# A change to a kernel

A Trainium2 kernel in raw Bass. Each change is traced through the code before it is run; then its result is given, and at the end why.

## The inputs

The reference program's inputs, by name, type and shape:

~~~text
L0_attn_x: float32 [1, 2048, 256]
L0_attn_q_a_w: float32 [682, 256]
L0_attn_q_a_ln: float32 [682]
L0_attn_q_b_w: float32 [2048, 682]
L0_attn_kv_a_w: float32 [96, 256]
L0_attn_kv_a_ln: float32 [32]
L0_attn_kv_b_w: float32 [3072, 32]
L0_attn_o_w: float32 [256, 2048]
L0_ffn_gate_w: float32 [256, 32]
L0_ffn_w_gate: float32 [32, 256, 176]
L0_ffn_w_up: float32 [32, 256, 176]
L0_ffn_w_down: float32 [32, 176, 256]
L0_ffn_sw_gate: float32 [256, 352]
L0_ffn_sw_up: float32 [256, 352]
L0_ffn_sw_down: float32 [352, 256]
L0_c: float32 [1, 256]
L0_wmod: float32 [256, 1536]
~~~

## The kernel

This version passes the check below. Parts that the changes do not touch are left out, as marked.

~~~python
from contextlib import ExitStack
import numpy as np
import concourse.bass as bass
from concourse import mybir
F32 = mybir.dt.float32
F32R = mybir.dt.float32r
F16 = mybir.dt.float16
I32 = mybir.dt.int32
U32 = mybir.dt.uint32
ALU = mybir.AluOpType
ACT = mybir.ActivationFunctionType
AX = mybir.AxisListType
ds = bass.ds
P = 128
S = 2048
D = 256
T = S // P
DK = D // P
H = 16
ROPE = 64
HALF = ROPE // 2
C = 32
QK = 128
V = 128
KA = ROPE + C
KS = KA + 1
QR = 682
RT = -(-QR // P)
RL = QR - (RT - 1) * P
HC = H * C
QC = 512
E = 32
TOPK = 6
GROUPS = 4
EPG = E // GROUPS
M = 176
MH = M // 2
WIN = DK * 2 * M
WOUT = 2 * D
SLOT_TILES = S * TOPK // P + E
TILES = SLOT_TILES + 2 * T
STEPS_V = 4 * 4 + 2
SCALE = float(1.0 / np.sqrt(np.float32(QK)))
STEPS = 32
P_SCALE = 2.0 ** 14
C_SCALE = 16.0
CP = 64
class Chain:
    def __init__(self, engine, semaphore):
        self.engine, self.semaphore, self.before, self.now = engine, semaphore, 0, 0
    def __call__(self, instruction):
        instruction.then_inc(self.semaphore, 1)
        self.now += 1
        self.engine.wait_ge(self.semaphore, self.before + self.now)
    def enter(self, i, each):
        self.start, self.each = self.before + self.now, each
        self.before, self.now = self.start + i * each, 0
    def leave(self, end, unit=1):
        assert self.now == self.each * unit, (self.now, self.each, unit)
        self.before, self.now = self.start + end * self.each, 0
def program(nc, a, out):
    top = ExitStack()
    with top:
        def sb(stack, name, cols, dt=F32, parts=P):
            return stack.enter_context(nc.sbuf_tensor(name, [parts, cols], dt))
# ... lines 66 to 71 left out
        slots_dram = nc.dram_tensor("expert_rows", [SLOT_TILES * P + S, D], F32, kind="Internal").ap()
        done_dram = nc.dram_tensor("expert_out", [TILES * P, D], F32, kind="Internal").ap()
# ... lines 74 to 85 left out
def mods_and_weights(nc, a, x, ident, ones, mod, wov, hT, weff, caug, cosq, sinq, k_hi, k_lo, slots_dram, cbar):
    st = ExitStack()
    with st:
        def sb(name, cols, dt=F32):
            return st.enter_context(nc.sbuf_tensor(name, [P, cols], dt))
        def pb(name, banks=1):
            return st.enter_context(nc.psum_tensor(name, [P, 512 * banks], F32))
        def sem(name):
            return st.enter_context(nc.semaphore(name))
# ... lines 95 to 166 left out
        NLW = 9
        @block.sync
        def _(sp):
            sp.sem_inc(a_mm, 2)
            sp.dma_start(x[:, :].rearrange("p (t d) -> p t d", t=T),
                         a["x"].rearrange("(t p) d -> p t d", p=P)).then_inc(ld_x, 16)
            sp.dma_start(ccol[:, 0:DK], a["c"]).then_inc(ld_mod, 16)
            sp.dma_start(wmod.rearrange("p (k n) -> p k n", k=DK),
                         a["wmod"].rearrange("(k p) n -> p k n", p=P)).then_inc(ld_mod, 16)
            sp.dma_start(wqaT[:, :].rearrange("p (k n) -> p k n", k=DK),
                         a["wqaT"].rearrange("(k p) n -> p k n", p=P)).then_inc(ld_w, 16)
            sp.dma_start(wkvT[:, :].rearrange("p (k n) -> p k n", k=DK),
                         a["wkvT"].rearrange("(k p) n -> p k n", p=P)).then_inc(ld_w, 16)
            sp.dma_start(lnkv[:, :], a["lnkv"]).then_inc(ld_w, 16)
            sp.dma_start(cosq[0:ROPE, :], a["cos"]).then_inc(ld_w, 16)
            sp.dma_start(sinq[0:ROPE, :], a["sin"]).then_inc(ld_w, 16)
            sp.dma_start(wqa[:, 0:(RT - 1) * D].rearrange("p (k n) -> p k n", n=D),
                         a["wqa"][0:(RT - 1) * P, :].rearrange("(k p) n -> p k n", p=P)).then_inc(ld_w, 16)
            sp.dma_start(wqa[0:RL, (RT - 1) * D:RT * D], a["wqa"][(RT - 1) * P:QR, :]).then_inc(ld_w, 16)
            sp.dma_start(lnq[:, :], a["lnq"]).then_inc(ld_w, 16)
            sp.dma_start(woT, a["woT"]).then_inc(ld_w, 16)
            sp.dma_start(wv, a["wv"]).then_inc(fold_ready, 16)
            sp.wait_ge(consts, 4)
            sp.dma_start(fold[ROPE:P, :].rearrange("p (h n) -> p h n", h=H)[:, :, ROPE:KA],
                         a["wk"].rearrange("p (h n) -> p h n", h=H)).then_inc(fold_ready, 16)
            with sp.Fori(0, H // 2) as trip_no:
                h = trip_no * 2
                for u in range(2):
                    sp.wait_ge(a_mm, h + u + 1)
                    sp.dma_start(wqb[:, u * QR:(u + 1) * QR],
                                 a["wqb"][:, ds((h + u) * QR, QR)]).then_inc(ld_qb[u], 16)
        @block.gpsimd
        def _(gp):
            step = Chain(gp, pool)
            step(gp.memset(ident[:, :], 0.0))
            step(gp.affine_select(out=ident[:, :], in_=ident[:, :], compare_op=ALU.not_equal, fill=1.0,
                                  base=0, pattern=[[-1, P]], channel_multiplier=1))
            step(gp.memset(ones[:, :], 1.0))
            step(gp.memset(zeros, 0.0))
            step(gp.memset(k_hi[KA:KS, :].bitcast(F32), 1.0))
            step(gp.memset(k_lo[KA:KS, :].bitcast(F32), 0.0))
            step(gp.memset(fold[:, :], 0.0))
            step(gp.memset(caug[:, :], 0.0))
            step(gp.memset(caug[:, :].rearrange("p (t n) -> p t n", t=T)[:, :, C:C + 1], 1.0))
            step(gp.tensor_copy(fold[0:ROPE, :].rearrange("p (h n) -> p h n", h=H)[:, :, 0:ROPE],
                                ident[0:ROPE, 0:ROPE].rearrange("p (h n) -> p h n", h=1).to_broadcast([ROPE, H, ROPE])))
            gp.sem_inc(consts, 4)
            rows = slots_dram.rearrange("(n p r) d -> n p (r d)", p=P, r=2)
            with gp.Fori(0, SLOT_TILES // 2) as n:
                gp.dma_start(rows[ds(n, 1), :, :].rearrange("a p n -> (a p) n"), zeros).then_inc(zeroed, 16)
            gp.wait_ge(zeroed, 16 * (SLOT_TILES // 2))
        @block.scalar
        def _(act):
            act.wait_ge(ld_mod, 32)
            act.activation(ccol[:, DK:2 * DK], ccol[:, 0:DK], ACT.Exp, scale=-1.0).then_inc(exp_c, 1)
            act.wait_ge(var_ready, 1)
            act.activation(rstd[:, :], tmp16[:, 0:T], ACT.Sqrt).then_inc(rstd_ready, 1)
            with act.Fori(0, T // 2) as trip_no:
                t = trip_no * 2
                for u in range(2):
                    act.wait_ge(ht_mm, t + u + 3)
                    act.wait_ge(kv_mm, t + u + 1)
                    act.copy(hTb[:, u * D:(u + 1) * D], pt[u][:, 0:D]).then_inc(ht_ready, 1)
                    act.copy(hT[:, :].rearrange("p (k s) -> p k s", k=DK)[:, :, ds((t + u) * P, P)],
                             pt[u][:, 0:D].rearrange("p (k s) -> p k s", k=DK)).then_inc(ht_ready, 1)
                    act.wait_ge(kv_mm, t + u + 3)
                    for c in range(2):
                        act.activation(pw[u][:, c * 512:c * 512 + 341], pw[u][:, c * 512:c * 512 + 341], ACT.Square,
                                       accum_out=ssq[:, ds((t + u) * 3 + c, 1)])
                    act.wait_ge(kv_ready, t + u + 3)
                    act.activation(junk[:, ds((t + u) * C, C)], ckv[:, ds((t + u) * KA + ROPE, C)], ACT.Square,
                                   accum_out=ssq[:, ds((t + u) * 3 + 2, 1)]).then_inc(squares_ready, 1)
            act.wait_ge(sums_ready, 2)
            act.activation(rq[:, :], tmp16[:, 0:T], ACT.Sqrt).then_inc(roots_ready, 1)
            act.activation(rc[:, :], tmp16[:, T:2 * T], ACT.Sqrt).then_inc(roots_ready, 1)
        @block.vector
        def _(v):
# ... lines 244 to 259 left out
            var = mv[:, :].rearrange("p (t n) -> p t n", n=2)[:, :, 1]
            v.tensor_scalar(tmp16[:, 0:T], var, 1e-5, None, ALU.add).then_inc(var_ready, 1)
            for c in range(3):
                v.wait_ge(mod_mm, c + 1)
# ... lines 264 to 357 left out
        def _(pe):
# ... lines 359 to 401 left out
            with pe.Fori(0, T // 2) as trip_no:
                t = trip_no * 2
                for u in range(2):
                    pe.wait_ge(diag_ready, t + u + 1)
                    pe.wait_ge(rq_used, t + u + 1)
                    pe.matmul(pt[u][:, 0:P], ones[:, :], diag[:, u * P:(u + 1) * P], start=True,
                              stop=True).then_inc(rq_mm, 1)
            pe.wait_ge(rq_used, T + 2)
            pe.sem_inc(a_used, 2)
# ... lines 411 to 444 left out
def attention(nc, hT, weff, caug, cosq, sinq, k_hi, k_lo, ident, cbar):
    st = ExitStack()
    with st:
        def sb(name, cols, dt=F32):
            return st.enter_context(nc.sbuf_tensor(name, [P, cols], dt))
        def pb(name, cols=QC):
            return st.enter_context(nc.psum_tensor(name, [P, cols], F32))
        def sem(name):
            return st.enter_context(nc.semaphore(name))
# ... lines 454 to 487 left out
        MAXIMA = (0, 0, 0, 0, 3, 3, 0, 3, 3, 3, 3, 3, 0, 3, 3, 4, 0, 3, 3, 3, 3, 3, 3, 3, 3, 3, 3, 3, 0, 0, 0, 0)
        PROJECT = (1, 5, 11, 15)
# ... lines 490 to 504 left out
        ALONE = [("project", c) for c in range(4)] + [("max", n) for n in range(4 * T)] + [("row", c) for c in range(4)]
        def x_base(h, first=False):
            return 8 if first else 10 * h + 7
        def x_use(h, what, first=False, last=False):
            if h is None:
                return {"project": 0, "row": 4}[what[0]] + what[1]
            uses = [w for todo in beside(first, last).values() for w in todo if w[0] in ("project", "row", "turn")]
            return x_base(h, first) + uses.index(what)
        block = st.enter_context(nc.Block())
        @block.gpsimd
        def _(gp):
            gp.memset(prob_scale[:, :], float(np.log(P_SCALE))).then_inc(zero_rows, 1)
            gp.wait_ge(zero_rows, 1)
            for u in range(2):
                gp.memset(q_lo[u][KA:KS, :].bitcast(F32), 0.0).then_inc(zero_rows, 1)
                gp.wait_ge(zero_rows, u + 2)
            with gp.Fori(0, H) as h:
                for s in range(STEPS):
                    n = h * STEPS + s
                    gp.wait_ge(p_ready, n + 3)
                    gp.wait_ge(o_mm, n + 1)
                    gp.tensor_tensor(prob_lo[s % 4][:, :], prob[s % 2][:, :], prob_hi[s % 4][:, :],
                                     ALU.subtract).then_inc(lo_ready, 1)
        @block.scalar
        def _(act):
            w3 = weff[:, :].rearrange("p (k n) -> p k n", k=DK)
            def copy_wq(h, u):
                act.wait_ge(q_ready, 4 * h + 1)
                act.copy(wq[u][:, :].rearrange("p (k n) -> p k n", k=DK), w3[:, :, ds(h * KA, KA)]).then_inc(wq_ready, 1)
            def head(h, u, more=True):
                for s in range(STEPS):
                    n = h * STEPS + s
                    act.wait_ge(s_mm, n + 1)
                    act.wait_ge(lo_ready, n + 1)
                    act.wait_ge(o_mm, n + 1)
                    act.activation(prob[s % 2][:, :], p_s[s % 2][:, :], ACT.Exp, bias=prob_scale[:, :],
                                   scale=SCALE)
                    act.activation(prob_hi[s % 4][:, :], p_s[s % 2][:, :], ACT.Exp, bias=prob_scale[:, :],
                                   scale=SCALE).then_inc(p_ready, 1)
                    if s == 24 and more:
                        copy_wq(h + 2, u)
            act.preload_act_table(ACT.Exp)
            for u in range(2):
                copy_wq(u, u)
            with act.Fori(0, (H - 2) // 2) as trip_no:
                h = trip_no * 2
                for u in range(2):
                    head(h + u, u)
            for u in range(2):
                head(H - 2 + u, u, more=False)
        @block.vector
        def _(v):
            step = Chain(v, vec)
            def project(c, g, u, use):
                tok = slice(c * QC, (c + 1) * QC)
                v.wait_ge(x_mm, use + 1)
                v.wait_ge(q_ready, 4 * g + c + 5)
                step(v.tensor_tensor(q_raw[0:KA, :], p_x[0:KA, :], cosq[0:KA, tok], ALU.mult))
                step(v.tensor_tensor(rot[HALF:ROPE, :], p_x[0:HALF, :], sinq[0:HALF, tok], ALU.mult))
                v.tensor_tensor(rot[0:HALF, :], p_x[HALF:ROPE, :], sinq[HALF:ROPE, tok], ALU.mult).then_inc(x_used, 1)
                v.wait_ge(x_used, use + 2)
                step(v.tensor_tensor(q_raw[0:ROPE, :], q_raw[0:ROPE, :], rot[0:ROPE, :], ALU.add))
                step(v.tensor_copy(q_hi[u][0:KA, tok], q_raw[0:KA, :]))
                v.tensor_tensor(q_lo[u][0:KA, tok], q_raw[0:KA, :], q_hi[u][0:KA, tok].bitcast(F32),
                                ALU.subtract).then_inc(q_ready, 1)
            def maximum(n, g):
                v.wait_ge(max_mm, 64 * g + n + 1)
                v.tensor_reduce(maxes[:, n:n + 1], p_m[n % 2][:, :], AX.X, ALU.max).then_inc(max_used, 1)
                if n == 4 * T - 1:
                    v.wait_ge(max_used, 64 * g + n + 3)
                    v.tensor_reduce(maxneg[:, :], maxes[:, :].rearrange("p (t c) -> p t c", c=4), AX.X, ALU.max,
                                    negate=True).then_inc(neg_ready, 1)
                    v.wait_ge(neg_ready, g + 1)
            def row(c, u, use):
                v.wait_ge(x_mm, use + 1)
                v.tensor_copy(q_hi[u][KA:KS, c * QC:(c + 1) * QC], p_x[KA:KS, :]).then_inc(x_used, 1)
            def copy_out(half, h):
                v.wait_ge(o_mm, STEPS * h + 16 * half + 16 + 4)
                v.tensor_copy(att_t[:, :], p_o[:, :]).then_inc(o_copied, 1)
            def turn(half, h, use):
                v.wait_ge(x_mm, use + 1)
                src = p_x[:, :].rearrange("p (b s n) -> p b s n", b=4, s=2)
                r = recip[:, :].rearrange("p (b s n) -> p b s n", b=4, s=2)
                step(v.reciprocal(r, src[:, :, :, C:C + 1]))
                dst = cbar[:, half * 8 * HC:(half + 1) * 8 * HC].rearrange("p (s b n) -> p b s n", s=2, b=4)
                v.tensor_tensor(dst[:, :, :, ds(h * C, C)], src[:, :, :, 0:C], r.to_broadcast([P, 4, 2, C]),
                                ALU.mult).then_inc(x_used, 1)
                v.wait_ge(x_used, use + 2)
            def head(h, u, first=False, last=False):
                for s, todo in beside(first, last).items():
                    for what in todo:
# ... lines 596 to 604 left out
                        else:
                            turn(c, h - c, x_use(h, what, first, last))
            v.tensor_scalar(c_hi[:, :], caug[:, :], C_SCALE, None, ALU.mult).then_inc(c_ready, 1)
            v.wait_ge(c_ready, 1)
            v.scalar_tensor_tensor(out=c_lo[:, :], in0=caug[:, :], scalar=C_SCALE, in1=c_hi[:, :], op0=ALU.mult,
# ... lines 610 to 630 left out
        def _(pe):
            for s, n in ((x_used, 1), (q_ready, 5), (max_used, 2), (p_ready, 2), (lo_ready, 2), (o_mm, 4), (o_copied, 1)):
                pe.sem_inc(s, n)
            def project(c, g, u, use):
                pe.wait_ge(wq_ready, g + 1)
                pe.wait_ge(x_used, use + 1)
                for k in range(DK):
                    last = pe.matmul(p_x[0:KA, :], wq[u][:, k * KA:(k + 1) * KA],
                                     hT[:, k * S + c * QC:k * S + (c + 1) * QC], start=(k == 0), stop=(k == DK - 1))
                last.then_inc(x_mm, 1)
            def maximum(n, g, u):
                j, kc = n // 4, n % 4
                if kc == 0:
                    pe.wait_ge(q_ready, 4 * g + j // 4 + 6)
                pe.wait_ge(max_used, 64 * g + n + 1)
                pe.matmul(p_m[n % 2][:, :], q_hi[u][0:KA, j * P:(j + 1) * P], k_hi[0:KA, kc * QC:(kc + 1) * QC],
                          start=True, stop=True).then_inc(max_mm, 1)
            def row(c, g, use):
                pe.wait_ge(neg_ready, g + 1)
                pe.wait_ge(x_used, use + 1)
                for j in range(4):
                    last = pe.matmul(p_x[KA:KS, j * P:(j + 1) * P], maxneg[:, 4 * c + j:4 * c + j + 1], ident[:, :],
                                     start=True, stop=True)
                last.then_inc(x_mm, 1)
            def turn(half, h, use):
                pe.wait_ge(o_copied, 2 * h + half + 2)
                pe.wait_ge(x_used, use + 1)
                for b in range(4):
                    last = pe.transpose(p_x[:, b * P:(b + 1) * P], att_t[:, b * P:(b + 1) * P], ident[:, :])
                last.then_inc(x_mm, 1)
            def scores(s, h, u, first, between):
                half, kt = s // 16, s % 16
                n = STEPS * h + s
                if kt == 0:
                    pe.wait_ge(x_used, x_base(h, first) + 2 * half - 1)
                pe.wait_ge(p_ready, n + 1)
                keys = slice(kt * P, (kt + 1) * P)
# ... lines 668 to 675 left out
            def weigh(s, h):
# ... lines 677 to 679 left out
                if kt == 0:
                    pe.wait_ge(o_copied, 2 * h + half + 1)
                for part, (cc, pp) in enumerate(((c_hi, prob_hi[s % 4]), (c_lo, prob_hi[s % 4]),
                                              (c_hi, prob_lo[s % 4]))):
# ... lines 684 to 687 left out
                last.then_inc(o_mm, 1)
            def head(h, u, first=False, last=False):
                for s, todo in beside(first, last).items():
                    maxima = [(lambda c=c: maximum(c, h + 1, 1 - u)) for kind, c in todo if kind == "max"]
# ... lines 692 to 724 left out
def ffn(nc, a, x, ident, mod, wov, cbar, slots_dram, done_dram, out):
    outer = ExitStack()
    with outer:
        def keep(name, cols, dt=F32):
            return outer.enter_context(nc.sbuf_tensor(name, [P, cols], dt))
        hall = keep("hall", T * D)
# ... lines 731 to 733 left out
        slot = keep("slot", T * 8, U32)
        slot_out = keep("slot_out", T * 8, U32)
        tile_expert = keep("tile_expert", TILES, I32)
# ... lines 737 to 740 left out
def project_out(nc, x, ident, mod, wov, cbar, mv, rstd):
    st = ExitStack()
    with st:
        def sb(name, cols, dt=F32):
            return st.enter_context(nc.sbuf_tensor(name, [P, cols], dt))
        def sem(name):
            return st.enter_context(nc.semaphore(name))
# ... lines 748 to 752 left out
        p_t = [st.enter_context(nc.psum_tensor(f"p_t{n}", [P, HC], F32)) for n in range(2)]
        p_y = [st.enter_context(nc.psum_tensor(f"p_y{n}", [P, D], F32)) for n in range(2)]
# ... lines 755 to 765 left out
        def _(gp):
            with gp.Fori(0, T // 2) as trip_no:
                t = trip_no * 2
                for u in range(2):
                    gp.wait_ge(ct_mm, t + u + 1)
                    gp.tensor_copy(cst[u][:, :], cbar[:, ds((t + u) * HC, HC)]).then_inc(c_ready, 1)
        @block.scalar
        def _(act):
            with act.Fori(0, T // 2) as trip_no:
                t = trip_no * 2
                for u in range(2):
                    act.wait_ge(ct_mm, t + u + 3)
                    act.wait_ge(y_mm, t + u + 1)
                    act.copy(ctb[u][:, :], p_t[u][:, :]).then_inc(ct_ready, 1)
            act.wait_ge(var_ready, 1)
            act.activation(rstd[:, :], var[:, :], ACT.Sqrt).then_inc(root_ready, 1)
        @block.vector
        def _(v):
            step = Chain(v, vec)
            with v.Fori(0, T // 2) as trip_no:
                t = trip_no * 2
                step.enter(t, 1)
                for u in range(2):
                    xt = x[:, ds((t + u) * D, D)]
                    v.wait_ge(y_mm, t + u + 3)
                    v.tensor_tensor(gated[:, :], p_y[u][:, :], mod[:, 2 * D:3 * D], ALU.mult).then_inc(y_used, 1)
                    v.wait_ge(y_used, t + u + 3)
                    step(v.tensor_tensor(xt, xt, gated[:, :], ALU.add))
            step.leave(T, 2)
            with v.Fori(0, T) as t:
                v.bn_stats(stats[:, ds(t * 6, 6)], x[:, ds(t * D, D)]).then_inc(stats_ready, 1)
            v.wait_ge(stats_ready, T)
            for t in range(T):
                last = v.bn_aggr(mv[:, t * 2:(t + 1) * 2], stats[:, t * 6:(t + 1) * 6])
            step(last)
            v.tensor_scalar(var[:, :], mv[:, :].rearrange("p (t n) -> p t n", n=2)[:, :, 1], 1e-5, None,
                            ALU.add).then_inc(var_ready, 1)
            v.wait_ge(root_ready, 1)
            step(v.reciprocal(rstd[:, :], rstd[:, :]))
        @block.tensor
        def _(pe):
            for s in (ct_mm, ct_ready, y_mm, y_used):
                pe.sem_inc(s, 2)
            with pe.Fori(0, T // 2) as trip_no:
                t = trip_no * 2
                for u in range(2):
                    pe.wait_ge(c_ready, t + u + 1)
                    pe.wait_ge(ct_ready, t + u + 1)
                    for g in range(4):
                        last = pe.transpose(p_t[u][:, g * P:(g + 1) * P], cst[u][:, g * P:(g + 1) * P], ident[:, :])
                    last.then_inc(ct_mm, 1)
                    pe.wait_ge(ct_ready, t + u + 3)
                    pe.wait_ge(y_used, t + u + 1)
                    for g in range(4):
                        last = pe.matmul(p_y[u][:, :], ctb[u][:, g * P:(g + 1) * P], wov[:, g * D:(g + 1) * D],
                                         start=(g == 0), stop=(g == 3))
                    last.then_inc(y_mm, 1)
def route(nc, a, x, ident, mod, mv, rstd, hall, weight, slot, slot_out, tile_expert, slots_dram):
    st = ExitStack()
    with st:
        def sb(name, cols, dt=F32):
            return st.enter_context(nc.sbuf_tensor(name, [P, cols], dt))
        def sem(name):
            return st.enter_context(nc.semaphore(name))
        PADG = 16
        PADE = E + 8
# ... lines 832 to 853 left out
        before = sb("before", (T + 1) * E)
# ... lines 855 to 862 left out
        p_t = [st.enter_context(nc.psum_tensor(f"p_tn{n}", [P, D], F32)) for n in range(2)]
        p_l = [st.enter_context(nc.psum_tensor(f"p_l{n}", [P, E], F32)) for n in range(2)]
        p_pos = st.enter_context(nc.psum_tensor("p_pos", [P, T * E], F32))
        p_cnt = st.enter_context(nc.psum_tensor("p_cnt", [P, E], F32))
# ... lines 867 to 883 left out
        def _(sp):
            for k in range(DK):
                sp.dma_start(gate[:, k * E:(k + 1) * E], a["gate"][k * P:(k + 1) * P, :]).then_inc(ld, 16)
            sp.dma_start(lower[:, :], a["lower"]).then_inc(ld, 16)
            sp.dma_start(thresholds[:, :], a["thresholds"]).then_inc(ld, 16)
            sp.dma_start(numbers[:, :], a["numbers"]).then_inc(ld, 16)
            sp.wait_ge(kept, T + 2)
            sp.dma_start(slots_dram[SLOT_TILES * P:SLOT_TILES * P + S, :].rearrange("(t p) d -> p t d", p=P),
                         hall[:, :].rearrange("p (t d) -> p t d", t=T)).then_inc(stored, 16)
            sp.wait_ge(stored, 16)
        @block.gpsimd
        def _(gp):
            step = Chain(gp, pool)
            step(gp.memset(ones[:, :], 1.0))
            step(gp.memset(gpad[:, :].rearrange("p (t n) -> p t n", t=T)[:, :, GROUPS:8], -1.0))
            step(gp.memset(gpad[:, :].rearrange("p (t n) -> p t n", t=T)[:, :, 8:PADG], 2.0))
            step(gp.memset(gkey[:, :], 2.0))
            step(gp.memset(ekey[:, :], 2.0))
            step(gp.memset(tsum[:, 0:T], float(E)))
            step(gp.memset(tsum[:, T:2 * T], float(E + 1)))
            step(gp.memset(before[:, 0:E], 0.0))
            gp.memset(epad[:, :].rearrange("p (t n) -> p t n", t=T)[:, :, E:PADE], 2.0).then_inc(pads, 1)
            gp.wait_ge(pads, 1)
            with gp.Fori(0, T // 2) as trip_no:
                t = trip_no * 2
                for u in range(2):
                    gp.wait_ge(h_ready, t + u + 1)
                    gp.tensor_copy(hall[:, ds((t + u) * D, D)], hb[u][:, :]).then_inc(kept, 1)
        @block.scalar
        def _(act):
            with act.Fori(0, T // 2) as trip_no:
                t = trip_no * 2
                for u in range(2):
                    act.wait_ge(t_mm, t + u + 3)
                    act.wait_ge(l_mm, t + u + 1)
                    act.copy(h2T[u][:, :], p_t[u][:, :]).then_inc(t_ready, 1)
                    act.wait_ge(l_mm, t + u + 3)
                    act.activation(sc[:, ds((t + u) * E, E)], p_l[u][:, :], ACT.Exp, scale=-1.0).then_inc(l_used, 1)
        @block.vector
        def _(v):
            step = Chain(v, vec)
            def t3(tensor, n=E):
                return tensor[:, :].rearrange("p (t n) -> p t n", n=n)
            with v.Fori(0, T // 2) as trip_no:
                t = trip_no * 2
# ... lines 929 to 939 left out
            v.wait_ge(ld, 16 * (DK + 3))
            step(v.tensor_scalar(sc[:, :], sc[:, :], 1.0, None, ALU.add))
            step(v.reciprocal(sc[:, :], sc[:, :]))
            step(v.tensor_reduce(t3(gpad, PADG)[:, :, 0:GROUPS],
# ... lines 944 to 951 left out
            step(last)
            step(v.tensor_scalar(t3(gmask, GROUPS), t3(grep, PADG)[:, :, 0:GROUPS], -5.0, None, ALU.is_equal))
            step(v.tensor_scalar(gpen[:, :], gmask[:, :], -1.0, None, ALU.add))
            by_group = lambda z: z.rearrange("p (t g n) -> p t g n", t=T, g=GROUPS)
            wide = lambda z: z[:, :].rearrange("p (t g n) -> p t g n", t=T, n=1).to_broadcast([P, T, GROUPS, EPG])
# ... lines 957 to 961 left out
            step(last)
            step(v.tensor_copy(t3(ekey, 8)[:, :, 0:TOPK], t3(etop, 8)[:, :, 0:TOPK]))
            for t in range(T):
                last = v.match_replace(erep[:, t * PADE:(t + 1) * PADE], ekey[:, t * 8:(t + 1) * 8],
                                       epad[:, t * PADE:(t + 1) * PADE], -5.0)
            step(last)
            v.tensor_scalar(t3(chosen), t3(erep, PADE)[:, :, 0:E], -5.0, None, ALU.is_equal).then_inc(chosen_ready, 1)
            v.wait_ge(chosen_ready, 1)
            with v.Fori(0, T) as t:
# ... lines 971 to 1000 left out
            step(last)
            step(v.tensor_scalar(t3(slot, 8)[:, :, 0:TOPK], t3(vtop, 8)[:, :, 0:TOPK], -1.0, None, ALU.add))
            step(v.tensor_scalar(t3(slot_out, 8)[:, :, 0:TOPK], t3(vtop, 8)[:, :, 0:TOPK], float(2 * S - 1), None,
                                 ALU.add))
            for j in range(TOPK):
                step(v.tensor_tensor(t3(tmp), t3(val), t3(vtop, 8)[:, :, j:j + 1].to_broadcast([P, T, E]),
                                     ALU.is_equal))
                step(v.tensor_tensor(tmp[:, :], tmp[:, :], wn[:, :], ALU.mult))
                step(v.tensor_reduce(t3(weight, 8)[:, :, j], t3(tmp), AX.X, ALU.add))
            te = texp[0:1, :].rearrange("p (t n) -> p t n", n=E)
            step(v.tensor_tensor(te, ends[0:1, :].rearrange("p (t n) -> p t n", t=1).to_broadcast([1, SLOT_TILES, E]),
                                 numbers[0:1, :].rearrange("p (t n) -> p t n", n=1).to_broadcast([1, SLOT_TILES, E]),
                                 ALU.is_le))
            step(v.tensor_reduce(tsum[0:1, 2 * T:TILES], te, AX.X, ALU.add))
            step(v.tensor_scalar(tsum[0:1, 2 * T:TILES], tsum[0:1, 2 * T:TILES], float(E - 1), None, ALU.min))
            step(v.tensor_copy(tile_expert[0:1, :], tsum[0:1, :]))
        @block.tensor
        def _(pe):
            for s in (t_mm, t_ready, l_mm, l_used, kept):
                pe.sem_inc(s, 2)
            pe.wait_ge(ld, 16 * (DK + 3))
            with pe.Fori(0, T // 2) as trip_no:
                t = trip_no * 2
                for u in range(2):
                    pe.wait_ge(h_ready, t + u + 1)
                    pe.wait_ge(t_ready, t + u + 1)
                    for k in range(DK):
                        last = pe.transpose(p_t[u][:, k * P:(k + 1) * P], hb[u][:, k * P:(k + 1) * P], ident[:, :])
                    last.then_inc(t_mm, 1)
                    pe.wait_ge(t_ready, t + u + 3)
                    pe.wait_ge(l_used, t + u + 1)
                    for k in range(DK):
                        last = pe.matmul(p_l[u][:, :], h2T[u][:, k * P:(k + 1) * P], gate[:, k * E:(k + 1) * E],
                                         start=(k == 0), stop=(k == DK - 1))
                    last.then_inc(l_mm, 1)
            pe.wait_ge(pads, 1)
            pe.wait_ge(chosen_ready, 1)
            pe.matmul(p_pos[:, :], lower[:, :], chosen[:, :], start=True, stop=False)
            pe.wait_ge(cum_ready, 1)
            pe.matmul(p_pos[:, :], ones[:, :], before[:, 0:T * E], start=False, stop=True).then_inc(pos_mm, 1)
            pe.matmul(p_cnt[:, :], ones[:, :], before[:, T * E:(T + 1) * E], start=True, stop=True).then_inc(pos_mm, 1)
def experts(nc, a, ident, hall, slot, tile_expert, slots_dram, done_dram):
    st = ExitStack()
    with st:
        def sb(name, cols, dt=F32, parts=P):
            return st.enter_context(nc.sbuf_tensor(name, [parts, cols], dt))
        def pb(name):
            return st.enter_context(nc.psum_tensor(name, [P, 512], F32))
        def sem(name):
            return st.enter_context(nc.semaphore(name))
        U = 8
        rows = [sb(f"rows{n}", D) for n in range(U)]
        w = [sb(f"w{n}", WIN + WOUT) for n in range(U)]
        rT = [sb("rT0", D), sb("rT1", D)]
        ex = [sb("ex0", M), sb("ex1", M)]
        hid = [sb("hid0", M), sb("hid1", M)]
        hidT = [sb("hidT0", 2 * P, parts=MH), sb("hidT1", 2 * P, parts=MH)]
        y = [sb(f"y{n}", D) for n in range(U)]
        stage = [sb("stage0", D), sb("stage1", D)]
        stage_slot = [sb("stage_slot0", 8, U32), sb("stage_slot1", 8, U32)]
        p_r = [pb("p_r0"), pb("p_r1")]
        p_g = [pb("p_g0"), pb("p_g1")]
        p_h = [pb("p_h0"), pb("p_h1")]
        p_y = [pb("p_d0"), pb("p_d1")]
        staged = sem("staged")
        issued = sem("issued")
        scattered = [sem("scattered0"), sem("scattered1")]
        row_ld = [sem(f"row_ld{n}") for n in range(U)]
        w_ld = [sem(f"w_ld{n}") for n in range(U)]
        r_mm = sem("r_mm")
        r_used = sem("r_used")
        g_mm = sem("g_mm")
        silued = sem("silued")
        hid_ready = sem("hid_ready")
        h_mm = sem("h_mm")
        h_used = sem("h_used")
        y_mm = sem("y_mm4")
        y_ready = sem("y_ready")
        y_out = [sem(f"y_out{n}") for n in range(U)]
        block = st.enter_context(nc.Block())
        CREDIT = {r_mm: U, r_used: 2, g_mm: 2, hid_ready: 2, h_mm: 2, h_used: 2, y_mm: U, y_ready: 2}
        @block.gpsimd
        def _(gp):
            gp.sem_inc(staged, 1)
            def scatter(t, u):
                gp.tensor_copy(stage[u][:, :], hall[:, ds((t + u) * D, D)])
                gp.tensor_copy(stage_slot[u][:, 0:TOPK], slot[:, ds((t + u) * 8, TOPK)]).then_inc(staged, 1)
                gp.wait_ge(staged, t + u + 2)
                gp.sem_inc(issued, 1)
                for j in range(TOPK):
                    gp.indirect_dma_start(
                        out=slots_dram[0:SLOT_TILES * P, :],
                        out_offset=bass.IndirectOffsetOnAxis(ap=stage_slot[u][:, j:j + 1], axis=0),
                        in_=stage[u][:, :], in_offset=None).then_inc(scattered[u], 16)
            for u in range(2):
                scatter(0, u)
            with gp.Fori(0, T // 2 - 1) as trip_no:
                t = 2 + trip_no * 2
                for u in range(2):
                    gp.wait_ge(scattered[u], 8 * TOPK * t)
                    scatter(t, u)
        @block.sync
        def _(sp):
            for s, n in CREDIT.items():
                sp.sem_inc(s, n)
            def load(i, u, row):
                e = sp.value_load(tile_expert[0:1, ds(i + u, 1)], min_val=0, max_val=E + 1)
                sp.wait_ge(r_mm, i + u + 1)
                sp.dma_start(rows[u][:, :], slots_dram[ds(row, P), :]).then_inc(row_ld[u], 16)
                sp.wait_ge(y_mm, i + u + 1)
                sp.dma_start(w[u][:, :], a["experts"][ds(e, 1), :, :].rearrange("a p n -> (a p) n")).then_inc(w_ld[u], 16)
            def store(n, u):
                sp.wait_ge(y_ready, n + 3)
                sp.dma_start(done_dram[ds(n * P, P), :], y[u][:, :]).then_inc(y_out[u], 16)
            for u in range(U):
                load(0, u, (u + SLOT_TILES) * P)
            with sp.Fori(1, T // U) as trip_no:
                i = trip_no * U
                for u in range(U):
                    load(i, u, (i + u + SLOT_TILES) * P)
                    store(i + u - U, u)
            with sp.Fori(0, T // U) as trip_no:
                i = T + trip_no * U
                for u in range(U):
                    load(i, u, (i + u + SLOT_TILES - T) * P)
                    store(i + u - U, u)
            for s in scattered:
                sp.wait_ge(s, 16 * TOPK * T // 2)
            with sp.Fori(0, (TILES - 2 * T) // U) as trip_no:
                i = 2 * T + trip_no * U
                for u in range(U):
                    load(i, u, (i + u - 2 * T) * P)
                    store(i + u - U, u)
            for u in range(U):
                store(TILES - U + u, u)
            for s in y_out:
                sp.wait_ge(s, 16 * TILES // U + 16)
        @block.scalar
        def _(act):
            def copy_rows(n, u):
                act.wait_ge(r_mm, n + U + 1)
                act.wait_ge(g_mm, n + 1)
                act.copy(rT[u % 2][:, :], p_r[u % 2][:, 0:D]).then_inc(r_used, 1)
            def silu_gate(n, u):
                act.wait_ge(g_mm, n + 3)
                act.wait_ge(hid_ready, n + 1)
                act.activation(ex[u % 2][:, :], p_g[u % 2][:, 0:M], ACT.Silu).then_inc(silued, 1)
            def copy_hidden(n, u):
                act.wait_ge(h_mm, n + 3)
                act.wait_ge(y_mm, n + U - 1)
                act.copy(hidT[u % 2][:, :], p_h[u % 2][0:MH, 0:2 * P]).then_inc(h_used, 1)
            def trip(n, u, left=U):
                copy_hidden(n, u)
                if left >= 2:
                    silu_gate(n + 2, u + 2)
                if left >= 3:
                    copy_rows(n + 3, u + 3)
            act.preload_act_table(ACT.Silu)
            copy_rows(0, 0)
            for n in range(2):
                silu_gate(n, n)
                copy_rows(n + 1, n + 1)
            with act.Fori(0, (TILES - U) // U) as trip_no:
                i = trip_no * U
                for u in range(U):
                    trip(i + u, u)
            for u in range(U):
                trip(TILES - U + u, u, U - 1 - u)
        @block.vector
        def _(v):
            def silu(n, u):
                up = p_g[u % 2][:, M:2 * M]
                v.wait_ge(silued, n + 1)
                v.wait_ge(h_mm, n + 1)
                v.tensor_tensor(hid[u % 2][:, :], ex[u % 2][:, :], up, ALU.mult).then_inc(hid_ready, 1)
            def copy_y(n, u):
                v.wait_ge(y_mm, n + U + 1)
                v.wait_ge(y_out[u], (n - u) * (16 // U) + 16)
                v.tensor_copy(y[u][:, :], p_y[u % 2][:, 0:D]).then_inc(y_ready, 1)
            for s in y_out:
                v.sem_inc(s, 16)
            for n in range(2):
                silu(n, n)
            with v.Fori(0, (TILES - U) // U) as trip_no:
                i = trip_no * U
                for u in range(U):
                    silu(i + u + 2, u + 2)
                    copy_y(i + u, u)
            for u in range(U):
                if u < U - 2:
                    silu(TILES - U + u + 2, u + 2)
                copy_y(TILES - U + u, u)
        @block.tensor
        def _(pe):
            def turn_rows(n, u, ring):
                pe.wait_ge(row_ld[u % U], ring)
                pe.wait_ge(r_used, n + 1)
                for k in range(DK):
                    last = pe.transpose(p_r[u % 2][:, k * P:(k + 1) * P], rows[u % U][:, k * P:(k + 1) * P], ident[:, :])
                last.then_inc(r_mm, 1)
            def gate_up(n, u, ring):
                pe.wait_ge(r_used, n + 3)
                pe.wait_ge(w_ld[u % U], ring)
                pe.wait_ge(hid_ready, n + 1)
                for k in range(DK):
                    last = pe.matmul(p_g[u % 2][:, 0:2 * M], rT[u % 2][:, k * P:(k + 1) * P],
                                     w[u % U][:, k * 2 * M:(k + 1) * 2 * M], start=(k == 0), stop=(k == DK - 1))
                last.then_inc(g_mm, 1)
            def turn_hidden(n, u):
                pe.wait_ge(hid_ready, n + 3)
                pe.wait_ge(h_used, n + 1)
                for k in range(2):
                    last = pe.transpose(p_h[u % 2][0:MH, k * P:(k + 1) * P], hid[u % 2][:, k * MH:(k + 1) * MH], ident[:, :])
                last.then_inc(h_mm, 1)
            def down(n, u):
                pe.wait_ge(h_used, n + 3)
                pe.wait_ge(y_ready, n + 1)
                for k in range(2):
                    last = pe.matmul(p_y[u % 2][:, 0:D], hidT[u % 2][:, k * P:(k + 1) * P],
                                     w[u % U][0:MH, WIN + k * D:WIN + (k + 1) * D], start=(k == 0), stop=(k == 1))
                last.then_inc(y_mm, 1)
            def trip(i, u, ring, left=U):
                n = i + u
                turn_hidden(n, u)
                if left >= 2:
                    gate_up(n + 2, u + 2, ring + (16 if u + 2 >= U else 0))
                if left >= 3:
                    turn_rows(n + 3, u + 3, ring + (16 if u + 3 >= U else 0))
                down(n, u)
            turn_rows(0, 0, 16)
            for n in range(2):
                gate_up(n, n, 16)
                turn_rows(n + 1, n + 1, 16)
            with pe.Fori(0, (TILES - U) // U) as trip_no:
                i = trip_no * U
                for u in range(U):
                    trip(i, u, i * (16 // U) + 16)
            for u in range(U):
                trip(TILES - U, u, 16 * (TILES // U), U - 1 - u)
def combine(nc, x, mod, weight, slot_out, done_dram, out):
    st = ExitStack()
    with st:
        def sb(name, cols, dt=F32):
            return st.enter_context(nc.sbuf_tensor(name, [P, cols], dt))
        def sem(name):
            return st.enter_context(nc.semaphore(name))
        PARTS = TOPK + 2
        got = [sb("got0", PARTS * D), sb("got1", PARTS * D)]
        slot_now = [sb("slot_now0", 8, U32), sb("slot_now1", 8, U32)]
        acc = [sb("acc0", D), sb("acc1", D)]
        slot_ready = sem("slot_ready")
        issued = sem("issued5")
        gathered = [sem("gathered0"), sem("gathered1")]
        shared = [sem("shared0"), sem("shared1")]
# ... lines 1255 to 1260 left out
        def _(gp):
            with gp.Fori(0, T // 2) as trip_no:
                t = trip_no * 2
                for u in range(2):
                    gp.wait_ge(used, t + u + 1)
                    gp.tensor_copy(slot_now[u][:, 0:TOPK], slot_out[:, ds((t + u) * 8, TOPK)]).then_inc(slot_ready, 1)
                    gp.wait_ge(slot_ready, t + u + 1)
                    gp.sem_inc(issued, 1)
                    for j in range(TOPK):
                        gp.indirect_dma_start(
                            out=got[u][:, j * D:(j + 1) * D], out_offset=None,
                            in_=done_dram,
                            in_offset=bass.IndirectOffsetOnAxis(ap=slot_now[u][:, j:j + 1], axis=0)
                        ).then_inc(gathered[u], 16)
        @block.sync
        def _(sp):
            sp.sem_inc(used, 2)
            for s in written:
                sp.sem_inc(s, 16)
            with sp.Fori(0, T // 2) as trip_no:
                t = trip_no * 2
                for u in range(2):
                    sp.wait_ge(used, t + u + 1)
                    for part in range(2):
                        sp.dma_start(got[u][:, (TOPK + part) * D:(TOPK + part + 1) * D],
                                     done_dram[ds((t + u + T * part) * P, P), :]).then_inc(shared[u], 16)
        @block.scalar
        def _(act):
            with act.Fori(0, T // 2) as trip_no:
                t = trip_no * 2
                for u in range(2):
                    act.wait_ge(done, t + u + 1)
                    act.dma_start(out[ds((t + u) * P, P), :], acc[u][:, :]).then_inc(written[u], 16)
            for s in written:
                act.wait_ge(s, 16 * T // 2 + 16)
        @block.vector
        def _(v):
            step = Chain(v, vec)
            with v.Fori(0, T // 2) as trip_no:
                t = trip_no * 2
                step.enter(t, TOPK + 1)
                for u in range(2):
                    g = got[u]
                    v.wait_ge(shared[u], 16 * t + 32)
                    v.wait_ge(gathered[u], 16 * TOPK // 2 * t + 16 * TOPK)
                    v.wait_ge(written[u], 8 * t + 16)
                    step(v.tensor_tensor(acc[u][:, :], g[:, TOPK * D:(TOPK + 1) * D], g[:, (TOPK + 1) * D:PARTS * D],
                                         ALU.add))
                    for j in range(TOPK):
                        ins = v.scalar_tensor_tensor(out=acc[u][:, :], in0=g[:, j * D:(j + 1) * D],
                                                     scalar=weight[:, ds((t + u) * 8 + j, 1)], in1=acc[u][:, :],
                                                     op0=ALU.mult, op1=ALU.add)
                        if j < TOPK - 1:
                            step(ins)
                        else:
                            ins.then_inc(used, 1)
                            v.wait_ge(used, t + u + 3)
                    step(v.tensor_tensor(acc[u][:, :], acc[u][:, :], mod[:, 5 * D:6 * D], ALU.mult))
                    v.tensor_tensor(acc[u][:, :], acc[u][:, :], x[:, ds((t + u) * D, D)], ALU.add).then_inc(done, 1)
            step.leave(T, 2)
def kernel(**inputs):
# ... lines 1322 to 1326 left out
    qb = given["L0_attn_q_b_w"].reshape(H, QK, QR)
    qb = np.concatenate([qb[:, QK - ROPE:][:, pairs], qb[:, :QK - ROPE]], axis=1)
    kva = given["L0_attn_kv_a_w"]
    kva = np.concatenate([kva[C:][pairs], kva[:C]], axis=0)
    kvb = given["L0_attn_kv_b_w"].reshape(H, QK - ROPE + V, C)
    lnq = np.zeros((RT * P,), f32)
    lnq[:QR] = given["L0_attn_q_a_ln"]
    inv = (f32(1.0) / (f32(128000.0) ** (np.arange(0, ROPE, 2, dtype=f32) / f32(ROPE)))).astype(f32)
    angle = (inv[:, None] * np.arange(S, dtype=f32)[None, :]).astype(f32).astype(np.float64)
    cos, sin = np.cos(angle).astype(f32), np.sin(angle).astype(f32)
    sw_gate, sw_up, sw_down = (given[f"L0_ffn_sw_{n}"] for n in ("gate", "up", "down"))
    w_in = np.concatenate([given["L0_ffn_w_gate"], given["L0_ffn_w_up"]], axis=2)
    shared_in = np.stack([np.concatenate([sw_gate[:, i * M:(i + 1) * M], sw_up[:, i * M:(i + 1) * M]], axis=1)
                          for i in range(2)])
    w_in = np.concatenate([w_in, shared_in]).reshape(E + 2, DK, P, 2 * M).transpose(0, 2, 1, 3).reshape(E + 2, P, WIN)
# ... lines 1342 to 1344 left out
    arrays = {
# ... lines 1346 to 1359 left out
        "gate": given["L0_ffn_gate_w"],
        "experts": np.concatenate([w_in, w_out], axis=2),
        "lower": np.triu(np.ones((P, P), f32), 1),
        "thresholds": np.broadcast_to(np.arange(T, dtype=f32) * P, (P, T)),
# ... lines 1364 to 1367 left out
    for name, array in arrays.items():
        array = np.ascontiguousarray(array)
        feed[f"in_{name}"] = array
        aps[name] = nc.dram_tensor(f"in_{name}", array.shape, mybir.dt.from_np(array.dtype), kind="ExternalInput").ap()
    out = nc.dram_tensor("out", [S, D], F32, kind="ExternalOutput").ap()
# ... lines 1373 to 1376 left out
~~~

## The check

Each version is built for the chip and then run in the instruction-level simulator with its race detector on. The run must end, and the outputs must be finite and agree with the reference within bounds. A version can fail by a data race, a semaphore race, a deadlock, NaN or inf, wrong values, a read of memory that it has not written, or a refusal by the build. The simulator fills memory that was never written with NaN and refuses most reads of bytes that still belong to an earlier tile. The race detector takes semaphore waits and drains, with what follows from them, as order. Queue order serves between TensorE's matmuls and transposes, except in the row-tile case below; on another engine it does not order a compute instruction's write after an earlier compute instruction's read, whatever the distance. It also counts as data races, when nothing orders them, two engines on one PSUM bank and 32-partition quadrant, reads included; two matmuls from different row tiles of one tiling mode into one bank and quadrant; and two Pool instructions in which different Q7 cores both read or both write the same 16 partitions, the cores being counted from each operand's start partition. A wait on an engine's compute instruction covers its earlier compute instructions. Most reads of SBUF or PSUM bytes last written under another tensor's name are refused, padding included.

## Change 1, to the kernel above

~~~diff
--- before.py
+++ after.py
@@ -1056,15 +1056,16 @@
         hid = [sb("hid0", M), sb("hid1", M)]
         hidT = [sb("hidT0", 2 * P, parts=MH), sb("hidT1", 2 * P, parts=MH)]
         y = [sb(f"y{n}", D) for n in range(U)]
-        stage = [sb("stage0", D), sb("stage1", D)]
-        stage_slot = [sb("stage_slot0", 8, U32), sb("stage_slot1", 8, U32)]
+        ST = 4
+        stage = [sb(f"stage{n}", D) for n in range(ST)]
+        stage_slot = [sb(f"stage_slot{n}", 8, U32) for n in range(ST)]
         p_r = [pb("p_r0"), pb("p_r1")]
         p_g = [pb("p_g0"), pb("p_g1")]
         p_h = [pb("p_h0"), pb("p_h1")]
         p_y = [pb("p_d0"), pb("p_d1")]
         staged = sem("staged")
         issued = sem("issued")
-        scattered = [sem("scattered0"), sem("scattered1")]
+        scattered = [sem(f"scattered{n}") for n in range(ST)]
         row_ld = [sem(f"row_ld{n}") for n in range(U)]
         w_ld = [sem(f"w_ld{n}") for n in range(U)]
         r_mm = sem("r_mm")
@@ -1081,51 +1082,42 @@
         CREDIT = {r_mm: U, r_used: 2, g_mm: 2, hid_ready: 2, h_mm: 2, h_used: 2, y_mm: U, y_ready: 2}
         @block.gpsimd
         def _(gp):
-            gp.sem_inc(staged, 1)
-            def scatter(t, u):
-                gp.tensor_copy(stage[u][:, :], hall[:, ds((t + u) * D, D)])
-                gp.tensor_copy(stage_slot[u][:, 0:TOPK], slot[:, ds((t + u) * 8, TOPK)]).then_inc(staged, 1)
-                gp.wait_ge(staged, t + u + 2)
-                gp.sem_inc(issued, 1)
-                for j in range(TOPK):
-                    gp.indirect_dma_start(
-                        out=slots_dram[0:SLOT_TILES * P, :],
-                        out_offset=bass.IndirectOffsetOnAxis(ap=stage_slot[u][:, j:j + 1], axis=0),
-                        in_=stage[u][:, :], in_offset=None).then_inc(scattered[u], 16)
-            for u in range(2):
-                scatter(0, u)
-            with gp.Fori(0, T // 2 - 1) as trip_no:
-                t = 2 + trip_no * 2
-                for u in range(2):
-                    gp.wait_ge(scattered[u], 8 * TOPK * t)
-                    scatter(t, u)
+            with gp.Fori(0, T // ST) as trip_no:
+                for u in range(ST):
+                    gp.wait_ge(staged, trip_no * ST + u + 1)
+                    gp.sem_inc(issued, 1)
+                    for j in range(TOPK):
+                        gp.indirect_dma_start(
+                            out=slots_dram[0:SLOT_TILES * P, :],
+                            out_offset=bass.IndirectOffsetOnAxis(ap=stage_slot[u][:, j:j + 1], axis=0),
+                            in_=stage[u][:, :], in_offset=None).then_inc(scattered[u], 16)
         @block.sync
         def _(sp):
             for s, n in CREDIT.items():
                 sp.sem_inc(s, n)
-            def load(i, u, row):
-                e = sp.value_load(tile_expert[0:1, ds(i + u, 1)], min_val=0, max_val=E + 1)
+            def load(i, u, row, weights=True):
+                if weights:
+                    e = sp.value_load(tile_expert[0:1, ds(i + u, 1)], min_val=0, max_val=E + 1)
                 sp.wait_ge(r_mm, i + u + 1)
                 sp.dma_start(rows[u][:, :], slots_dram[ds(row, P), :]).then_inc(row_ld[u], 16)
                 sp.wait_ge(y_mm, i + u + 1)
+                if not weights:
+                    sp.sem_inc(w_ld[u], 16)
+                    return
                 sp.dma_start(w[u][:, :], a["experts"][ds(e, 1), :, :].rearrange("a p n -> (a p) n")).then_inc(w_ld[u], 16)
             def store(n, u):
                 sp.wait_ge(y_ready, n + 3)
                 sp.dma_start(done_dram[ds(n * P, P), :], y[u][:, :]).then_inc(y_out[u], 16)
-            for u in range(U):
-                load(0, u, (u + SLOT_TILES) * P)
-            with sp.Fori(1, T // U) as trip_no:
-                i = trip_no * U
-                for u in range(U):
-                    load(i, u, (i + u + SLOT_TILES) * P)
-                    store(i + u - U, u)
-            with sp.Fori(0, T // U) as trip_no:
-                i = T + trip_no * U
-                for u in range(U):
-                    load(i, u, (i + u + SLOT_TILES - T) * P)
-                    store(i + u - U, u)
+            assert T == 2 * U
+            for half in range(2):
+                for group in range(2):
+                    i = half * T + group * U
+                    for u in range(U):
+                        load(i, u, (group * U + u + SLOT_TILES) * P, weights=group == 0)
+                        if i:
+                            store(i + u - U, u)
             for s in scattered:
-                sp.wait_ge(s, 16 * TOPK * T // 2)
+                sp.wait_ge(s, 16 * TOPK * T // ST)
             with sp.Fori(0, (TILES - 2 * T) // U) as trip_no:
                 i = 2 * T + trip_no * U
                 for u in range(U):
@@ -1181,7 +1173,21 @@
                 v.sem_inc(s, 16)
             for n in range(2):
                 silu(n, n)
-            with v.Fori(0, (TILES - U) // U) as trip_no:
+            def stage_tile(t, u, again):
+                if again:
+                    v.wait_ge(scattered[u], t * (16 * TOPK // ST))
+                v.tensor_copy(stage[u][:, :], hall[:, ds((t + u) * D, D)])
+                v.tensor_copy(stage_slot[u][:, 0:TOPK], slot[:, ds((t + u) * 8, TOPK)]).then_inc(staged, 1)
+            def shared_tiles(i, t, again=True):
+                for u in range(U):
+                    if u in (0, 1, 3, 5):
+                        stage_tile(t, (u + 1) // 2, again)
+                    silu(i + u + 2, u + 2)
+                    copy_y(i + u, u)
+            shared_tiles(0, 0, again=False)
+            with v.Fori(1, T // ST) as trip_no:
+                shared_tiles(trip_no * U, trip_no * ST)
+            with v.Fori(T // ST, (TILES - U) // U) as trip_no:
                 i = trip_no * U
                 for u in range(U):
                     silu(i + u + 2, u + 2)
~~~

### Trace

1. Hunks in order.
 - Allocation: `stage` and `stage_slot` grow from 2 to `ST = 4` tensors, and `scattered` grows from 2 to 4 semaphores.
 - gpsimd: the two `tensor_copy` calls and the initial `sem_inc(staged, 1)` go. One `Fori(0, 4)` with four slots waits on `staged` and issues six scatters per tile.
 - sync: `load` gains `weights`. With False it skips the value load and the weight DMA, and does `sp.sem_inc(w_ld[u], 16)`. Tiles 0..31 are unrolled, and the wait on `scattered` uses `T // ST`.
 - vector: `stage_tile` and `shared_tiles` are added, and the loop is split into a peeled trip 0, `Fori(1, 4)` and `Fori(4, 19)`.

2. Constants: T=16, U=8, SLOT_TILES = 2048*6/128 + 32 = 128, TILES = 160. `assert T == 2 * U` holds. The vector loop formerly ran trips 0..18 ((160-8)/8 = 19). Now it runs 0, 1..3 and 4..18, so every tile 0..151 is still covered once. Growth is 2*1024 + 2*32 = 2112 bytes per partition, which is small. Two semaphores are added.

3. Slot mapping. `if u in (0, 1, 3, 5): stage_tile(t, (u + 1) // 2, again)` gives 0, 1, 2, 3. With t = 0, 4, 8, 12 the tiles staged are 0..15 in order, so `staged` reaches 16. gpsimd waits for `trip_no * ST + u + 1`: 1 at first, 7 at trip 1 slot 2, 16 at the last. Dropping the initial increment matches the change from +2 to +1.

4. Who writes the staged bytes? Vector writes `stage[u]` whole and columns 0:6 of `stage_slot[u]`. The increment sits on the second copy, and the check lets a wait on a compute instruction cover the engine's earlier compute instructions. Each scatter reads `stage_slot[u][:, j:j + 1]` for j below 6, so nothing unwritten is read. The values are below 16384, and the Trainium skill states the Vector engine's fp32 arithmetic is exact for integers below 2^24, so the U32 copy keeps indices exact. Both operands are in SBUF, legal for Vector.

5. Can Vector overwrite a slot still being read? From trip 1, `v.wait_ge(scattered[u], t * (16 * TOPK // ST))` needs t*24: 96, 192, 288. Each use of slot u adds 6*16 = 96. Six DMAs share one semaphore, which the Trainium skill warns about where a partial count is waited for. Here the wait equals the full sum of everything issued, because the next six follow a `staged` value that Vector raises only after this wait. Completion is thus exact, and no later increment can fill the count. The overwrite is ordered.

6. End of scattering. Each semaphore gets 4*96 = 384, and sync waits for `16 * TOPK * T // ST` = 384 on all four. The row loads from the routed region start after that. More scatters may be in flight together, up to 24. Do their destinations clash? Six columns per token come from `vtop` and address separate slots. Parts of the routing are left out, but its numbers are untouched. Source rows of different slots come from different tensors.

7. Source tensors `hall` and `slot` are now read by Vector. `hall` was written by gpsimd and `slot` by Vector in `route`, whose instructions sit in an earlier block. The old gpsimd code read Vector's `slot` over the same boundary. Within `route`, sync also waits `kept` to T + 2 before storing `hall`. The line that opens that block is not printed. Nothing in `experts` writes either tensor, so there is no new conflict inside it.

8. Weight reuse. Tiles 0..7 load expert E into w[0..7], tiles 8..15 use the same. `tsum[:, 0:T]` is E and `tsum[:, T:2 * T]` is E + 1, so indices 16..23 load E + 1 for 16..31. Row addresses `group * U + u + SLOT_TILES` give shared tiles 0..15 in both halves, as before.

9. Is w[u] overwritten while tile 8+u uses it? The load for tile 16+u waits `y_mm >= 17 + u`; with credit 8 that means down of tile 8+u has finished. TensorE completes matmuls in order, so its gate matmuls are done too. Tile 32+u's load waits likewise for tile 24+u.

10. Does `sem_inc(w_ld[u], 16)` make a semaphore race? Tile u waits w_ld[u] at 16, fed by the DMA alone. The increment for tile 8+u follows `y_mm >= 9 + u`, i.e. down of tile u, which PE issued after passing the 16 wait. So the DMA's 16 has arrived and the wait is over. Ring for tile 8+u is 8*2+16 = 32 = 16+16. Tile 16+u needs 48, tile 24+u 64, tile 32+u 80: five additions, each after the previous wait. No different increments can meet one wait.

11. Deadlock question at the boundary. PE's trip 29 does `turn_rows(32)` before `down(29)`, and row tile 32 loads only after all 384s. Last staging of slot 3 is at i=24, u=5, ahead of `silu(31)` and `copy_y(29)`, behind `copy_y(28)`. `down(28)` needs `gate_up(30)` and `turn_rows(31)`, all loaded before sync's wait. `copy_y(28)` needs y_out[4] >= 24*2+16 = 64: credit 16 plus stores 4, 12, 20. Sync has issued up to store(23), whose `y_ready >= 26` needs only `copy_y(23)`. ACT's `copy_hidden(28)` needs y_mm 35, i.e. tile 26 down. So slot 3 is staged, scatters finish and sync proceeds. A placement after `copy_y(29)` would have hung; this one closes.

12. Earlier trips: `stage_tile` waits only on gpsimd, which waits only on earlier staging, so no cycle forms. At start `silu(0)`, `silu(1)` need only loads 0 and 1. Sync's unrolled stores begin at i=8 with `store(0, 0)` after `load(8, 0)`, the former order; `load(8)` needs `y_mm >= 9`, i.e. tile 0. The last stores end y_out at 16*20+16 = 336, matching the final wait.

13. Neighbours on Vector: the staging copies touch neither `hid`, `y` nor PSUM, so no added bank use and no unguarded same-engine read after write. gpsimd no longer runs any compute here. With weights False, `e` is never used because of the `return`.

14. Weighing: no fault emerged. The riskiest accesses are the reuse of `stage[u]`, closed by `v.wait_ge(scattered[u], t * (16 * TOPK // ST))`, and the shared-weight increment, closed by `sp.wait_ge(y_mm, i + u + 1)`. The remaining doubt lies in the unprinted block boundary. The forecast is a pass.

Verdict before the run: it passes the check (chance of passing: 91 in 100).

### Result

The version passed the check.

## Why change 1 passed

A near version deadlocked:

~~~text
DeadlockException: Deadlock detected!
simulate(): machine quiescent with 5 timeline(s) still parked — deadlock:
  Core 0: PL waits for DVE, DVE waits for PE, PE waits for SP, SP waits for PL.
  The program has branches, so an instruction said to be still to come may never run.
  Core 0: PL is stuck at I-7164 (EventSemaphore, just before kernel.py:1090): staged (Sem177) is 15 and must be >= 16. DVE I-8223 (TensorCopy, kernel.py:1180) adds 1 on each pass of its loop, and DVE is stuck in that loop at I-8328; 3 more instructions would add to it.
[cut]
~~~

From that version to this one:

~~~diff
--- before.py
+++ after.py
@@ -1181,6 +1181,6 @@
             def shared_tiles(i, t, again=True):
                 for u in range(U):
-                    if u % 2 == 0:
-                        stage_tile(t, u // 2, again)
+                    if u in (0, 1, 3, 5):
+                        stage_tile(t, (u + 1) // 2, again)
                     silu(i + u + 2, u + 2)
                     copy_y(i + u, u)
~~~

The tightest place is the last staging, tile 15, in the trip with i = 24. Sync loads row tile 32 only after `sp.wait_ge(s, 16 * TOPK * T // ST)` reaches 384 on every `scattered`, so that load needs tile 15 staged and scattered. TensorE's `trip` issues `turn_rows(n + 3, ...)` before `down(n, u)`, so `down(29)` stands behind `turn_rows(32)`. `copy_y(29)` needs y_mm 38: credit 8 plus 30 downs, tile 29 included. Tile 15 must therefore be staged before `copy_y(29)` on Vector.

`if u in (0, 1, 3, 5)` stages it at u = 5, ahead of `silu(31)` and `copy_y(29)`. The preceding `copy_y(28)` needs `down(28)`, behind `turn_rows(31)`, whose load sync issues before the wait, and y_out[4] at 64, whose last store, 20, sync also issues before the wait.

The near version's `if u % 2 == 0` put slot 3 at u = 6, after `copy_y(29)`. Its message closes the ring: PL waits for DVE, DVE for PE, PE for SP, SP for PL, with `staged` 15 where 16 is needed. DVE's I-8328 is likely the wait in `copy_y(29)`; the message does not print it. The deciding rule comes from the code: each engine's waits stand in its own instruction order. The simulator pass does not settle a chip run, which is not run.

The trace in hindsight. Step 11 decided it: it placed the last staging at i = 24, u = 5, followed `turn_rows(32)` back to the 384 waits, and said that a placement after `copy_y(29)` would hang, which the near version's run shows. Its counts recompute: y_out[4] 64 from 16 plus three stores, `y_ready` 26, y_mm 35. Step 7 left the end of the `route` block open, as the line that opens that block is not printed; the pass shows no race there in the simulator. Step 6 leaned on partly left-out routing for distinct destinations.

To carry over. When work that a loader waits for moves onto an engine that also drains the pipeline, check that its last piece stands before the first drain whose producer is queued behind that loader's next load.
